# A change to a kernel

A Trainium2 kernel in raw Bass. Each change is traced through the code before it is run; then its result is given, and at the end why.

## The inputs

From the reference program:

~~~python
kernel_name = 'mk_prb_d1_jaxref_r4_e0f608'
~~~

The reference program's inputs, by name, type and shape:

~~~text
L0_attn_x: float32 [2, 2048, 512]
L0_attn_qkv_w: float32 [1536, 512]
L0_attn_qkv_norm_w: float32 [512]
L0_attn_proj_w: float32 [512, 512]
L0_attn_proj_norm_w: float32 [512]
L0_attn_norm_w: float32 [512]
L0_attn_s: float32 [16]
L0_ffn_w_gate: float32 [512, 8]
L0_ffn_w_gate_up: float32 [8, 512, 512]
L0_ffn_w_down: float32 [8, 256, 512]
L0_ffn_w_sh_gate_up: float32 [512, 2048]
L0_ffn_w_sh_down: float32 [1024, 512]
~~~

## The kernel

This version passes the check below. Parts that the changes do not touch are left out, as marked.

~~~python
from contextlib import ExitStack
import concourse.bass as bass
from concourse import mybir
ALU = mybir.AluOpType
ACT = mybir.ActivationFunctionType
AX = mybir.AxisListType
F32 = mybir.dt.float32
F16 = mybir.dt.float16
I32 = mybir.dt.int32
P = 128
DIM = 512
HEADS = 16
# ... lines 13 to 26 left out
EXPERTS = 8
TOPK = 2
FFN = 256
# ... lines 30 to 34 left out
TOKENS = 4096
SLOT_TILES = (TOKENS * TOPK // P + EXPERTS - 1 + 1) // 2 * 2
AHEAD = 4
class Ring:
    BANKS = 3
# ... lines 40 to 44 left out
    def at(cls, name, step):
# ... lines 46 to 50 left out
        q, par, last = step
        i = (cls.LAST if last else cls.STEP).index(name)
        bank = i % cls.BANKS
        here = (cls.LAST if last else cls.STEP)[:i]
# ... lines 55 to 57 left out
    def before(cls, name, step):
# ... lines 59 to 67 left out
        first = isinstance(step[0], int) and step[0] == 0 and step[1] == 0
        names = cls.FRONT if first else cls.STEP
        held = latest(names, len(names) - cls.BANKS + 1 + i % cls.BANKS)
        return held, 0 if held in cls.FRONT else -1
def build(nc, x, qkv_w, qkv_nw, proj_w, proj_nw, norm_w, s, w_gate, w_gu, w_dn, w_sgu, w_sdn, out):
    B, N, C = x.shape
    NCH = N // P
    QKV = qkv_w.shape[0]
    E = w_gate.shape[1]
    QT = QKV // P
    x_steps = x.rearrange("b (n p) c -> n p b c", p=P)
    x1_dram = nc.dram_tensor("x1_dram", [B * N, C], F32, kind="Internal").ap()
# ... lines 80 to 86 stand in the diff
    sgu = w_sgu.rearrange("(k p) (h g c) -> g h p k c", p=P, h=2, c=FFN)
    sdn = w_sdn.rearrange("(g f p) c -> g p f c", p=P, f=FT)
    setup_ctx = ExitStack()
    with ExitStack() as kept:
        def sb(ctx, name, shape, dt=F32):
            return ctx.enter_context(nc.sbuf_tensor(name, shape, dt))
        setup_sems = []
        def sem(ctx, name):
            s_ = ctx.enter_context(nc.semaphore(name))
            if ctx is setup_ctx:
                setup_sems.append(s_)
            return s_
        ident = sb(kept, "ident", [P, P])
        ones = sb(kept, "ones", [P, P])
        logits = sb(kept, "logits", [P, B, NCH, E])
        wmax = sb(kept, "wmax", [P, 4, NCH])
# ... lines 103 to 137 left out
        with setup_ctx as c:
# ... lines 139 to 200 left out
            def _(act):
                with nc.allow_non_contiguous_dma(reason="small vectors laid out as columns"):
                    act.dma_start(s_b[:], s.rearrange("(a h) -> a h", a=1).to_broadcast([P, HEADS])).then_inc(in_small, 16)
# ... lines 204 to 207 left out
                    for dst, src in ((qnw_b, qkv_nw), (nw_b, norm_w), (pnw_b, proj_nw)):
                        act.dma_start(dst[:], src.rearrange("(a h) -> a h", a=1).to_broadcast([P, DIM])).then_inc(in_small, 16)
# ... lines 210 to 230 left out
            def _(pool):
# ... lines 232 to 241 left out
                pool.affine_select(out=minus16[:], in_=minus16[:], compare_op=ALU.not_equal, fill=-1.0, base=0,
                                   pattern=[[-1, P]], channel_multiplier=1).then_inc(ident_ready, 1)
# ... lines 244 to 254 left out
            def _(v):
                steps = [0]
                def link(ins):
                    steps[0] += 1
                    ins.then_inc(dve, 1)
                    v.wait_ge(dve, steps[0])
# ... lines 261 to 288 left out
                v.tensor_reduce(gmax[:], wg[:], AX.XY, ALU.max, apply_absolute_value=True).then_inc(gmax_ready, 1)
# ... lines 290 to 315 left out
            def _(pe):
                pe.wait_ge(ident_ready, 1)
                pe.wait_ge(sums_ready, WPARTS)
                pe.matmul(tot[:], ones[:], asum[:], start=True, stop=True).then_inc(tot_ready, 1)
# ... lines 320 to 341 left out
def attention(nc, ctx, sb, sem, k):
# ... lines 343 to 346 left out
    x_steps, x1_steps, xn_steps, NCH, B = k["x_steps"], k["x1_steps"], k["xn_steps"], k["NCH"], k["B"]
    wmax, xT_dram = k["wmax"], k["xT_dram"]
# ... lines 349 to 355 left out
    with ExitStack() as c:
# ... lines 357 to 372 left out
        on = sb(c, "on", [P, B, DIM])
# ... lines 374 to 406 left out
        full = [sem(c, f"ring_full{i}") for i in range(Ring.BANKS)]
# ... lines 408 to 418 left out
        S = {n: sem(c, n) for n in names.split()}
# ... lines 420 to 447 left out
        def filled(eng, name, st):
            b, n = Ring.at(name, st)
            eng.wait_ge(full[b], n + 1)
            return ring[b]
        @block.sync
        def _(sp):
# ... lines 454 to 466 left out
            def load_weights(q, par):
                n = 2 * q + par
                for w, size, a in zip(flat, PART, START):
                    sp.dma_start(wraw[:, par, a:a + size], w[:, bass.ds(n * size, size)]).then_inc(wraw_in[par], 16)
# ... lines 471 to 502 left out
            for par in range(2):
                sp.wait_ge(xn_out[par], 16 * (NCH // 2))
                sp.wait_ge(x1_out[par], 16 * NCH)
                sp.wait_ge(xT_out[par], 16 * (NCH // 2))
# ... lines 507 to 778 left out
        def _(v):
# ... lines 780 to 782 left out
            def norm_stats(q, par):
# ... lines 784 to 790 left out
                v.tensor_scalar(ve[:, par], var, LN_EPS, None, ALU.add).then_inc(S["ve_ready"], 1)
# ... lines 792 to 796 left out
                v.tensor_scalar(hv2[:, par], hv[:, par], F32_EPS, None, ALU.add).then_inc(S["hv2_ready"], 1)
            def norm(q, par):
# ... lines 799 to 803 left out
                for u in range(B):
                    v.tensor_scalar(xn[:, par, u], xl[:, par, u], mv[:, par, u, 0:1], rstd[:, par, u:u + 1],
                                    ALU.subtract, ALU.mult).then_inc(S["xn_ready"], 1)
# ... lines 807 to 840 left out
            def weight_scales():
# ... lines 842 to 846 left out
                v.wait_ge(S["wmax_ready"], NCH)
                v.tensor_reduce(wtop[:], wmax[:], AX.X, ALU.max).then_inc(S["top_ready"], 1)
# ... lines 849 to 877 left out
            def masked_kv(u, q, par, st):
# ... lines 879 to 881 left out
                v.tensor_tensor(kvm[:, u], bank[:].rearrange("p (g e) -> p g e", g=KT),
                                bmask[:, None, :].to_broadcast([P, KT, P]), ALU.mult).then_inc(S["kvm_ready"], 1)
# ... lines 884 to 901 left out
            def second_norm(u, q, par):
# ... lines 903 to 906 left out
                v.tensor_scalar(z2[:, c1], ss2[:, c1], 1.0 / DIM, F32_EPS, ALU.mult, ALU.add).then_inc(S["z2_ready"], 1)
# ... lines 908 to 917 left out
            def residual(u, q, par, st):
# ... lines 919 to 924 left out
                v.scalar_tensor_tensor(out=x1[:, u], in0=bank[:], scalar=g2[:, c1], in1=xr[:, u],
                                       op0=ALU.mult, op1=ALU.add).then_inc(S["x1_ready"], 1)
# ... lines 927 to 982 left out
        def _(pool):
# ... lines 984 to 988 left out
            def decayed_q(q, par):
                n = 2 * q + par
                pool.wait_ge(S["q_ready"], 2 * n + 2)
                pool.tensor_tensor(qlam[:, par].rearrange("p g (u t) -> p g u t", u=B),
                                   qT[:, par].rearrange("p g (u t) -> p g u t", u=B),
                                   lamq[:, :, None, :].to_broadcast([P, KT, B, P]), ALU.mult
                                   ).then_inc(S["qlam_ready"], 1)
            def update(u, q, par):
                n = 2 * q + par
                pool.wait_ge(S["kvm_ready"], 2 * n + u + 1)
                pool.tensor_tensor(state[:, u], state[:, u], lamT[:, :, None].to_broadcast([P, KT, P]), ALU.mult
                                   ).then_inc(S["decayed"], 1)
                pool.wait_ge(S["decayed"], 2 * n + u + 1)
                pool.tensor_tensor(state[:, u], state[:, u], kvm[:, u], ALU.add).then_inc(state_ready[u], 1)
# ... lines 1003 to 1017 left out
                update(1, q, par)
            run_steps(pool, prologue, step)
            pool.wait_ge(S["top_ready"], 1)
# ... lines 1021 to 1028 stand in the diff
    TT = B * NCH
    UNITS = SLOT_TILES + AHEAD
    raw, raw_in = k["raw"], k["raw_in"]
    wscale, gate_inv, up_inv, out_inv = k["wscale"], k["gate_inv"], k["up_inv"], k["out_inv"]
# ... lines 1033 to 1035 left out
    with ExitStack() as c:
        WG = sb(c, "WG", [P, GROUPS + EXPERTS, KT, 2, 2 * FFN], F16)
        WD = sb(c, "WD", [P, GROUPS + EXPERTS, FT, 2, DIM], F16)
        posi = sb(c, "posi", [P, TOPK, TT], I32)
        slots = sb(c, "slots", [P, UNITS, 2], I32)
        unit_e = sb(c, "unit_e", [P, UNITS], I32)
# ... lines 1042 to 1044 left out
        idx = sb(c, "idx", [P, 2, 1], I32)
        xg = sb(c, "xg", [P, 2, DIM])
        idx_ready = sem(c, "idx_ready")
        xg_in = [sem(c, f"xg_in{i}") for i in range(2)]
        def index(v, q, par):
            r = 2 * q + par
            v.tensor_copy(idx[:, par], slots[:, bass.ds(r, 1), 0]).then_inc(idx_ready, 1)
        def gather(pool, q, par, passed):
            r = 2 * q + par
            wait_apart(pool, idx_ready, r + 1, passed)
            pool.indirect_dma_start(out=xg[:, par], out_offset=None, in_=xn_dram,
                                    in_offset=bass.IndirectOffsetOnAxis(ap=idx[:, par, 0:1], axis=0)
                                    ).then_inc(xg_in[par], 16)
        def at_step(a, n):
            return a[n] if isinstance(n, int) else a[bass.ds(n, 1)][0]
        def load_tokens(sp, half, par, n):
            sp.dma_start(xT[:, par], at_step(xT_dram, n)).then_inc(x_ins[half][par], 16)
            sp.dma_start(x1[:, par], at_step(x1_steps, n)).then_inc(x_ins[half][par], 16)
        def gate_up(pe, gu, x, w, tokens):
            for h in range(2):
                for f in range(FT):
                    a0 = h * FFN + f * P
                    for kk in range(KT):
                        for a, b in PASSES:
                            ins = pe.matmul(gu[:, h, f * tokens:(f + 1) * tokens],
                                            w[:, kk, b, a0:a0 + P],
                                            x[:, kk, a], start=(kk == 0 and (a, b) == PASSES[0]),
                                            stop=(kk == KT - 1 and (a, b) == PASSES[-1]))
            return ins
        def gate_up_rows(pe, gu, bank, x, w, parts):
            done = [(kk, a, b) for kk in range(KT) for a, b in PASSES]
            for i in parts:
                kk, a, b = done[i]
                ins = pe.matmul(gu[bank][:], x(kk, a), w[:, 0, kk, b, :],
                                start=(i == 0), stop=(i == len(done) - 1))
            return ins
        def down(pe, y, act_hl, w, first, last):
            for f in range(FT):
                for a, b in PASSES:
                    ins = pe.matmul(y[:], act_hl[a][:, f, :], w[:, f, b, :] if len(w.shape) == 4 else w[:, 0, f, b, :],
                                    start=(first and f == 0 and (a, b) == PASSES[0]),
# ... lines 1086 to 1091 stand in the diff
                sg = sb(c, f"sg_{half}", [P, FT, B * P])
                actv = sb(c, f"actv_{half}", [P, 2, FT, B * P])
                ah = sb(c, f"ah_{half}", [P, 2, FT, B * P], F16)
                al = sb(c, f"al_{half}", [P, 2, FT, B * P], F16)
                ys = sb(c, f"ys_{half}", [P, B, DIM])
                gu = [c.enter_context(nc.psum_tensor(f"gu{i}_{half}", [P, 2, FT * B * P], F32)) for i in range(2)]
                yp = [c.enter_context(nc.psum_tensor(f"yp{i}_{half}", [P, DIM], F32)) for i in range(2)]
                names = "gu_full act_ready sg_ready ah_ready al_ready y_full y_read sp_passed pool_passed"
                S = {x: sem(c, x) for x in names.split()}
                x_in = x_ins[half]
                y_out = [sem(c, f"y_out{i}") for i in range(B)]
                if half == 0:
                    high = sem(c, "high")
                    split = sem(c, "split")
                    room = WG[:, GROUPS + EXPERTS - 5:].rearrange("p g k s c -> p (g k s c)").bitcast(F32)
                    R, used_room = {}, 0
                    for x, shape in dict(
                            beats=[TT, EXPERTS, EXPERTS], ties=[TT, EXPERTS, EXPERTS], mx=[TT], shifted=[TT, EXPERTS],
                            pexp=[TT, EXPERTS], psum_=[TT], prec=[TT], prob=[TT, EXPERTS], rank=[TT, EXPERTS],
                            chosen=[TOPK, TT, EXPERTS], sel=[TT, EXPERTS], wsel=[TT, EXPERTS], wsum=[TT], wrecip=[TT],
# ... lines 1112 to 1118 stand in the diff
                        names_ = "abc"[:len(shape)]
                        flat_ = room[:, used_room:used_room + size]
                        R[x] = flat_ if len(shape) == 1 else flat_.rearrange(
                            f"p ({' '.join(names_)}) -> p {' '.join(names_)}", **dict(zip(names_[1:], shape[1:])))
                        used_room += size
                    over = room[:, 0:2 * TT * EXPERTS * EXPERTS]
                    R["picked"] = over[:, 0:TOPK * TT * EXPERTS].rearrange("p (k t e) -> p k t e", k=TOPK, t=TT)
                    R["pickedc"] = over[:, TOPK * TT * EXPERTS:2 * TOPK * TT * EXPERTS].rearrange(
# ... lines 1127 to 1134 stand in the diff
                    const_chain = sem(c, "const_chain")
                    shifted_ready = sem(c, "shifted_ready")
# ... lines 1137 to 1146 stand in the diff
                    gy = room[:, 0:2 * B * TOPK].rearrange("p (u i) c -> p u i c", u=B)
                    x1o = room[:, 2 * B * TOPK:2 * B * TOPK + 2 * B].rearrange("p (s u) c -> p s u c", s=2)
                    yo = xg
                    S |= {x: sem(c, x) for x in "gidx_ready ysum_ready own_ready oldsum_ready old_ready".split()}
# ... lines 1151 to 1153 left out
                def run_steps(eng, step):
                    step(0, 0, True, False)
                    step(0, 1, False, False)
                    with eng.Fori(1, HALF // 2 - 1) as q:
                        step(q, 0, False, False)
                        step(q, 1, False, False)
                    step(HALF // 2 - 1, 0, False, False)
                    step(HALF // 2 - 1, 1, False, True)
                def unit(q, par, g):
                    return GROUPS * (2 * q + par) + g
                def early(q, par):
                    return isinstance(q, int) and 2 * q + par < 2
                def pieces(g, late_only):
                    if late_only:
                        late = g - GROUPS // 2
                        return range(late * PIECES // 2, (late + 1) * PIECES // 2) if late >= 0 else ()
                    more = PIECES - GROUPS
                    return range(g + min(g, more), g + 1 + min(g + 1, more))
                block = c.enter_context(nc.Block())
                @block.sync
                def _(sp):
                    def load(q, par):
                        n = 2 * q + par
                        if half == 0 or not (isinstance(n, int) and n == 0):
                            load_tokens(sp, half, par, n + n0)
                        if half == 1:
                            sp.dma_start(x1o[:, par], at_step(x1_steps, n)).then_inc(xo_in[par], 16)
                    def raw_shared(g):
                        sp.wait_ge(split, PIECES * (g - 1))
                        load_group(sp, k, g)
                    def raw_routed(q, par):
                        e = 2 * q + par
                        wait_apart(sp, split, PIECES * (e + GROUPS - 1), S["sp_passed"])
# ... lines 1187 to 1190 left out
                    if half == 0:
                        for g in range(2, GROUPS):
                            raw_shared(g)
                    def step(q, par, first, last):
# ... lines 1195 to 1203 stand in the diff
                                sp.wait_ge(S["y_read"], B * n)
# ... lines 1205 to 1213 stand in the diff
                                dst = at_step(x1_steps, n + n0)
                            else:
                                sp.wait_ge(S["own_ready"], B * n + u + 1)
                                dst = at_step(out_steps, n + n0)
                            sp.dma_start(dst[:, u], ys[:, u]).then_inc(y_out[u], 16)
                            if half == 1:
# ... lines 1220 to 1227 stand in the diff
                            sp.wait_ge(yo_out[u], 16 * HALF)
                @block.tensor
                def _(pe):
                    if half == 0:
                        pe.wait_ge(split, PIECES)
                    pe.wait_ge(x_in[0], 32)
                    gate_up(pe, gu[0], xT[:, 0], WG[:, 0], B * P).then_inc(S["gu_full"], 1)
                    def step(q, par, first, last):
                        n = 2 * q + par
                        for g in range(GROUPS):
                            i = unit(q, par, g)
                            if not (last and g == GROUPS - 1):
                                g1 = (g + 1) % GROUPS
# ... lines 1241 to 1243 left out
                                elif half == 0 and first:
                                    pe.wait_ge(split, PIECES * (g1 + 1))
                                if not (first and g == 0):
                                    pe.wait_ge(S["act_ready"], i)
                                gate_up(pe, gu[g1 % 2], xT[:, p1], WG[:, g1], B * P).then_inc(S["gu_full"], 1)
                            pe.wait_ge(S["al_ready"], i + 1)
                            for u in range(B):
                                if g == 0 and not first:
                                    pe.wait_ge(S["y_read"], B * (n - 1) + u + 1)
                                rows = slice(u * P, (u + 1) * P)
                                ins = down(pe, yp[u], (ah[:, g % 2, :, rows], al[:, g % 2, :, rows]), WD[:, g],
                                           g == 0, g == GROUPS - 1)
                                if g == GROUPS - 1:
                                    ins.then_inc(S["y_full"], 1)
                            if half == 0 and isinstance(i, int) and i == GROUPS:
                                pe.wait_ge(sel_ready, 1)
                                pe.wait_ge(const_ready, 1)
# ... lines 1261 to 1266 stand in the diff
                    def high_part(place, b, i, gu_scale, dn_scale):
                        dst = WG[:, place, i, 0, :] if i < KT else WD[:, place, i - KT, 0, :]
                        act.activation(dst, raw[:, b, i], ACT.Copy, scale=gu_scale if i < KT else dn_scale).then_inc(high, 1)
# ... lines 1270 to 1272 left out
                            high_part(g, g % 2, i, wscale[:, 2:3], wscale[:, 3:4])
                    def high_routed(q, par, i):
                        e = 2 * q + par
                        place = e + GROUPS
                        if i == 0:
                            act.wait_ge(raw_in[par], 48 * (q + 1 + GROUPS // 2))
                        if isinstance(e, int):
                            high_part(place, par, i, wscale[:, 0:1], wscale[:, 1:2])
                            return
                        dst = WG[:, bass.ds(place, 1), i, 0, :] if i < KT else WD[:, bass.ds(place, 1), i - KT, 0, :]
                        act.activation(dst, raw[:, par:par + 1, i], ACT.Copy,
                                       scale=wscale[:, 0:1] if i < KT else wscale[:, 1:2]).then_inc(high, 1)
                    if half == 0:
                        high_group(0)
# ... lines 1287 to 1289 left out
                    def step(q, par, first, last):
                        for g in range(GROUPS):
                            i = unit(q, par, g)
# ... lines 1293 to 1297 left out
                            if half == 0:
                                if first and g < GROUPS - 2:
# ... lines 1300 to 1304 left out
                def _(v):
                    steps = [0]
                    def link(ins):
                        steps[0] += 1
                        ins.then_inc(rc, 1)
                        v.wait_ge(rc, steps[0])
                    def low_part(place, b, i, gu_scale, dn_scale):
                        w = WG[:, place, i] if i < KT else WD[:, place, i - KT]
                        v.scalar_tensor_tensor(out=w[:, 1, :], in0=raw[:, b, i], scalar=gu_scale if i < KT else dn_scale,
                                               in1=w[:, 0, :], op0=ALU.mult, op1=ALU.subtract).then_inc(split, 1)
# ... lines 1315 to 1318 left out
                    def low_routed(q, par, i):
                        e = 2 * q + par
                        v.wait_ge(high, PIECES * (e + GROUPS) + i + 1)
# ... lines 1322 to 1326 left out
                        v.scalar_tensor_tensor(out=w[:, 0, 1, :], in0=raw[:, par, i],
                                               scalar=wscale[:, 0:1] if i < KT else wscale[:, 1:2],
                                               in1=w[:, 0, 0, :], op0=ALU.mult, op1=ALU.subtract).then_inc(split, 1)
# ... lines 1330 to 1337 left out
                    def compare():
                        of, by = R["prob"][:, :, :, None], R["prob"][:, :, None, :]
                        v.wait_ge(const_ready, 1)
# ... lines 1341 to 1345 left out
                    def ranks():
# ... lines 1347 to 1349 left out
                        v.tensor_scalar(R["sel"], R["rank"], float(TOPK), None, ALU.is_lt).then_inc(sel_ready, 1)
                        v.wait_ge(sel_ready, 1)
                    def combine_weights():
                        link(v.tensor_tensor(R["wsel"], R["sel"], R["prob"], ALU.mult))
                        link(v.tensor_reduce(R["wsum"], R["wsel"], AX.X, ALU.add))
                        link(v.reciprocal(R["wrecip"], R["wsum"]))
                        link(v.tensor_tensor(R["comb"], R["wsel"], R["wrecip"][:, :, None].to_broadcast([P, TT, EXPERTS]),
                                             ALU.mult))
                    def positions():
                        v.wait_ge(counts_ready, 1)
                        link(v.tensor_copy(R["tots"], rp[:, 1, :].rearrange("p (t e) -> p t e", e=EXPERTS)))
                        a, b, d = R["tots"], R["cumA"], 1
                        while d < TT:
                            v.tensor_copy(b[:, 0:d], a[:, 0:d])
                            link(v.tensor_tensor(b[:, d:], a[:, d:], a[:, 0:TT - d], ALU.add))
                            a, b, d = b, (R["cumB"] if b is R["cumA"] else R["cumA"]), 2 * d
                        v_counts = a[:, TT - 1]
                        link(v.tensor_tensor(R["used"], v_counts[:, :, None].to_broadcast([P, EXPERTS, TT]),
                                             R["steps128"][:, None, :].to_broadcast([P, EXPERTS, TT]), ALU.is_gt))
                        link(v.tensor_reduce(R["tiles"], R["used"], AX.X, ALU.add))
                        link(v.tensor_tensor(R["before"], R["lower"],
                                             R["tiles"][:, None, :].to_broadcast([P, EXPERTS, EXPERTS]), ALU.mult))
                        link(v.tensor_reduce(R["base"], R["before"], AX.X, ALU.add))
                        v.tensor_tensor(R["ends"], R["base"], R["tiles"], ALU.add)
                        link(v.tensor_tensor(R["pos"], a[:], R["tots"], ALU.subtract))
                        link(v.tensor_tensor(R["pos"], R["pos"], rp[:, 0, :].rearrange("p (t e) -> p t e", e=EXPERTS),
                                             ALU.add))
                        link(v.tensor_scalar(R["base"], R["base"], float(P), None, ALU.mult))
                        link(v.tensor_tensor(R["pos"], R["pos"], R["base"][:, None, :].to_broadcast([P, TT, EXPERTS]),
                                             ALU.add))
                    def send():
# ... lines 1381 to 1395 stand in the diff
                                        ).then_inc(shifted_ready, 1)
                        low_group(0)
                        low_group(1)
                    def token_outputs(q, par):
                        n = 2 * q + par
                        for u in range(B):
# ... lines 1402 to 1404 left out
                            v.scalar_tensor_tensor(out=ys[:, u], in0=yp[u][:], scalar=out_inv[:, 1:2], in1=x1[:, par, u],
                                                   op0=ALU.mult, op1=ALU.add).then_inc(S["y_read"], 1)
                        if half == 1:
                            for u in range(B):
                                v.wait_ge(S["y_read"], B * n + u + 1)
                                v.wait_ge(gy_in[u], 64 * (n + 1))
                                v.tensor_tensor(ys[:, u], ys[:, u], gy[:, u, 0], ALU.add).then_inc(S["ysum_ready"], 1)
                                v.wait_ge(S["ysum_ready"], B * n + u + 1)
                                v.tensor_tensor(ys[:, u], ys[:, u], gy[:, u, 1], ALU.add).then_inc(S["own_ready"], 1)
                    def gather_places(q, par, u):
                        n = 2 * q + par
                        v.wait_ge(gy_in[u], 64 * n)
                        for i, m in enumerate((n + n0, n)):
                            col = posi[:].rearrange("p k (u n) -> p k u n", u=B)[:, :, u, bass.ds(m, 1)]
                            ins = v.tensor_copy(gidx[:, u, TOPK * i:TOPK * (i + 1)], col[:, :, 0])
                        ins.then_inc(S["gidx_ready"], 1)
                    def step(q, par, first, last):
# ... lines 1422 to 1424 left out
                        for g in range(GROUPS):
                            i = unit(q, par, g)
# ... lines 1427 to 1432 left out
                            v.tensor_tensor(al[:, g % 2], actv[:, g % 2], ah[:, g % 2], ALU.subtract
                                            ).then_inc(S["al_ready"], 1)
                            if g == 0 and not first:
                                token_outputs(*((q, 0) if par == 1 else (q - 1, 1)))
                            if half == 0:
                                if first and g < GROUPS - 2:
                                    low_group(g + 2)
                                for piece in pieces(g, early(q, par)):
                                    low_routed(q, par, piece)
                            if half == 0 and isinstance(i, int) and i < 2 * GROUPS:
# ... lines 1443 to 1449 stand in the diff
                            token_outputs(q, par)
                    run_steps(v, step)
                @block.gpsimd
# ... lines 1453 to 1460 stand in the diff
                        pool.affine_select(out=R["lower"], in_=R["lower"], compare_op=ALU.is_gt, fill=0.0, base=0,
# ... lines 1462 to 1478 stand in the diff
                    def step(q, par, first, last):
                        n = 2 * q + par
                        for u in range(B):
                            if not first:
# ... lines 1483 to 1485 left out
                            for i in range(2 * TOPK):
                                pool.indirect_dma_start(
                                    out=gy[:, u, i], out_offset=None, in_=y_dram,
                                    in_offset=bass.IndirectOffsetOnAxis(ap=gidx[:, u, i:i + 1], axis=0)).then_inc(gy_in[u], 16)
                        for u in range(B):
# ... lines 1491 to 1493 left out
                            pool.tensor_tensor(yo[:, u], x1o[:, par, u], gy[:, u, 2], ALU.add).then_inc(S["oldsum_ready"], 1)
                            pool.wait_ge(S["oldsum_ready"], B * n + u + 1)
                            pool.tensor_tensor(yo[:, u], yo[:, u], gy[:, u, 3], ALU.add).then_inc(S["old_ready"], 1)
                    run_steps(pool, step)
        def routed():
            with ExitStack() as c:
# ... lines 1500 to 1506 left out
                gu = [c.enter_context(nc.psum_tensor(f"rgu{i}", [P, 2 * FFN], F32)) for i in range(2)]
# ... lines 1508 to 1511 left out
                S = {x: sem(c, "r_" + x) for x in names.split()}
# ... lines 1513 to 1521 left out
                def _(sp):
# ... lines 1523 to 1530 left out
                    for par in range(2):
                        sp.wait_ge(y_out[par], 16 * (SLOT_TILES // 2))
                @block.gpsimd
                def _(pool):
# ... lines 1535 to 1541 left out
                    for par in range(2):
                        pool.wait_ge(xg_in[par], 16 * (SLOT_TILES // 2 + 2))
                @block.tensor
                def _(pe):
# ... lines 1546 to 1559 left out
                    gate_up_rows(pe, gu, 0, xs(0), WG[:, place(0)], range(3 * KT)).then_inc(S["gu_full"], 1)
                    def tile(q, par, first, places):
# ... lines 1562 to 1572 left out
                        gate_up_rows(pe, gu, 1 - par, xs(1 - par), WG[:, nxt], REST).then_inc(S["gu_full"], 1)
# ... lines 1574 to 1580 left out
                    def some(h, first):
# ... lines 1582 to 1613 left out
                def _(v):
# ... lines 1615 to 1618 left out
                    def x_low(q, par):
                        r = 2 * q + par
                        v.wait_ge(S["xh_ready"], r + 1)
                        v.scalar_tensor_tensor(out=xh[:, par, 1], in0=xt[:], scalar=X_SCALE, in1=xh[:, par, 0],
                                               op0=ALU.mult, op1=ALU.subtract).then_inc(S["xl_ready"], 1)
# ... lines 1624 to 1629 left out
                    def step(q, par, first):
# ... lines 1631 to 1636 left out
                        v.tensor_tensor(al[:, par], at[par][:], ah[:, par], ALU.subtract).then_inc(S["al_ready"], 1)
# ... lines 1638 to 1664 left out
~~~

## The check

Each version is built for the chip and then run in the instruction-level simulator with its race detector on. The run must end, and the outputs must be finite and agree with the reference within bounds. A version can fail by a data race, a semaphore race, a deadlock, NaN or inf, wrong values, a read of memory that it has not written, or a refusal by the build. The simulator fills memory that was never written with NaN and refuses most reads of bytes that still belong to an earlier tile.

## Change 1, to the kernel above

~~~diff
--- before.py
+++ after.py
@@ -80,7 +80,6 @@
     xn_dram = nc.dram_tensor("xn_dram", [B * N, C], F32, kind="Internal").ap()
     xT_dram = nc.dram_tensor("xT_dram", [NCH, P, KT, 2, B * P], F16, kind="Internal").ap()
     y_dram = nc.dram_tensor("y_dram", [SLOT_TILES * P, C], F32, kind="Internal").ap()
-    slot_dram = nc.dram_tensor("slot_dram", [(SLOT_TILES + AHEAD) * P, 2], I32, kind="Internal").ap()
     out_steps = out.rearrange("b (n p) c -> n p b c", p=P)
     x1_steps = x1_dram.rearrange("(b n p) c -> n p b c", b=B, p=P)
     xn_steps = xn_dram.rearrange("(b n p) c -> n p b c", b=B, p=P)
@@ -1021,8 +1020,8 @@
             pool.partition_all_reduce(wall[:], wtop[:], P, R_MAX).then_inc(S["all_ready"], 1)
 def experts(nc, sb, sem, k):
     ident, ones, logits, wmax = k["ident"], k["ones"], k["logits"], k["wmax"]
-    x1_steps, out_steps, xT_dram, xn_dram, y_dram, slot_dram = (
-        k[x] for x in "x1_steps out_steps xT_dram xn_dram y_dram slot_dram".split())
+    x1_steps, out_steps, xT_dram, xn_dram, y_dram = (
+        k[x] for x in "x1_steps out_steps xT_dram xn_dram y_dram".split())
     w_gu, w_dn, w_sgu, w_sdn, NCH, B = (k[x] for x in "w_gu w_dn w_sgu w_sdn NCH B".split())
     GROUPS = w_sdn.shape[0] // FFN
     HALF = NCH // 2
@@ -1086,6 +1085,7 @@
                                     stop=(last and f == FT - 1 and (a, b) == PASSES[-1]))
             return ins
         FIRST, REST = range(0, 6), range(6, 3 * KT)
+        PAIRS = TOPK * TT // (GROUPS * (HALF - 4))
         def shared(half):
             n0 = half * HALF
             with ExitStack() as c:
@@ -1112,7 +1112,7 @@
                             comb=[TT, EXPERTS], cumA=[TT, EXPERTS], cumB=[TT, EXPERTS], tots=[TT, EXPERTS],
                             used=[EXPERTS, TT], tiles=[EXPERTS], lower=[EXPERTS, EXPERTS], before=[EXPERTS, EXPERTS],
                             base=[EXPERTS], ends=[EXPERTS], pos=[TT, EXPERTS], posk=[TOPK, TT], unitf=[UNITS],
-                            steps128=[TT], unit_no=[UNITS], earlier=[P]).items():
+                            steps128=[TT], earlier=[P]).items():
                         size = 1
                         for d in shape:
                             size *= d
@@ -1127,8 +1127,18 @@
                         "p (k t e) -> p k t e", k=TOPK, t=TT)
                     R["passed"] = over[:, 2 * TOPK * TT * EXPERTS:2 * TOPK * TT * EXPERTS + UNITS * EXPERTS].rearrange(
                         "p (n e) -> p n e", e=EXPERTS)
-                    payload = sb(c, f"payload_{half}", [P, TOPK, TT, 2], I32)
-                    blank = sb(c, f"blank_{half}", [P, UNITS * 2], I32)
+                    tokens = sb(c, f"tokens_{half}", [P, TOPK * TT])
+                    weights = sb(c, f"weights_{half}", [P, TOPK * TT])
+                    rowi = sb(c, f"rowi_{half}", [P, TOPK * TT], I32)
+                    rowf = sb(c, f"rowf_{half}", [P, TOPK * TT])
+                    tilef = sb(c, f"tilef_{half}", [P, TOPK * TT])
+                    row_no = sb(c, f"row_no_{half}", [P, P])
+                    unit_no = sb(c, f"unit_no_{half}", [P, UNITS])
+                    late = WG[:, GROUPS + EXPERTS - 2:].rearrange("p g k s c -> p (g k s c)").bitcast(F32)
+                    at_row = xg[:].rearrange("p b (m r) -> p b m r", m=PAIRS)
+                    at_unit = late[:, 0:PAIRS * UNITS].rearrange("p (m n) -> p m n", m=PAIRS)
+                    sent = late[:, PAIRS * UNITS:5 * PAIRS * UNITS].rearrange("p (b m v n) -> p b m v n", b=2, m=PAIRS, v=2)
+                    slot_ps = c.enter_context(nc.psum_tensor("slot_ps", [P, 2, UNITS], F32))
                     rp = c.enter_context(nc.psum_tensor("rp", [P, 2, TT * EXPERTS], F32))
                     rc = sem(c, "routing_chain")
                     const_ready = sem(c, "const_ready")
@@ -1137,10 +1147,14 @@
                     pexp_ready = sem(c, "pexp_ready")
                     sel_ready = sem(c, "sel_ready")
                     counts_ready = sem(c, "counts_ready")
-                    payload_ready = sem(c, "payload_ready")
-                    blank_out = sem(c, "blank_out")
-                    slot_out = sem(c, "slot_out")
-                    slot_in = sem(c, "slot_in")
+                    row_ready = sem(c, "row_ready")
+                    tile_ready = sem(c, "tile_ready")
+                    unit_ready = sem(c, "unit_ready")
+                    sent_ready = sem(c, "sent_ready")
+                    sent_used = sem(c, "sent_used")
+                    slots_ready = sem(c, "slots_ready")
+                    zero_ready = sem(c, "zero_ready")
+                    units_ready = sem(c, "units_ready")
                 else:
                     gidx = sb(c, f"gidx_{half}", [P, B, 2 * TOPK], I32)
                     room = raw[:].rearrange("p b i c -> p (b i) c")
@@ -1195,9 +1209,6 @@
                         n = 2 * q + par
                         if half == 0:
                             raw_routed(q, par)
-                            if last:
-                                sp.wait_ge(slot_out, 16 * TOPK * TT)
-                                sp.dma_start(slots[:], slot_dram.rearrange("(a p) b -> p a b", p=P)).then_inc(slot_in, 16)
                         if not last:
                             q1, p1 = (q, 1) if par == 0 else (q + 1, 0)
                             if not first:
@@ -1205,9 +1216,6 @@
                                 if half == 1:
                                     sp.wait_ge(S["old_ready"], B * n)
                             load(q1, p1)
-                        if first and half == 0:
-                            sp.wait_ge(const_ready, 1)
-                            sp.dma_start(slot_dram.rearrange("(p a) b -> p (a b)", p=P), blank[:]).then_inc(blank_out, 16)
                         for u in range(B):
                             if half == 0:
                                 sp.wait_ge(S["y_read"], B * n + u + 1)
@@ -1220,8 +1228,6 @@
                                 sp.wait_ge(S["old_ready"], B * n + u + 1)
                                 sp.dma_start(at_step(out_steps, n)[:, u], yo[:, u]).then_inc(yo_out[u], 16)
                     run_steps(sp, step)
-                    if half == 0:
-                        sp.wait_ge(slot_in, 16)
                     for u in range(B):
                         sp.wait_ge(y_out[u], 16 * HALF)
                         if half == 1:
@@ -1261,6 +1267,19 @@
                                 flat = R["sel"].rearrange("p t e -> p (t e)")
                                 pe.matmul(rp[:, 0, :], R["earlier"], flat, start=True, stop=True)
                                 pe.matmul(rp[:, 1, :], ones[:], flat, start=True, stop=True).then_inc(counts_ready, 1)
+                            if half == 0 and isinstance(i, int) and i == 2 * GROUPS - 1:
+                                pe.wait_ge(zero_ready, 1)
+                                pe.matmul(slot_ps[:].rearrange("p b n -> p (b n)"), ones[:],
+                                          sent[:, 0, 0].rearrange("p b n -> p (b n)"), start=True, stop=False,
+                                          skip_group_check=True).then_inc(sent_used, 1)
+                            if half == 0 and not isinstance(i, int):
+                                c_ = unit(q, par, g) - 2 * GROUPS
+                                pe.wait_ge(sent_ready, c_ + 1)
+                                for m in range(PAIRS):
+                                    ins = pe.matmul(slot_ps[:].rearrange("p b n -> p (b n)"), at_row[:, g % 2, m],
+                                                    sent[:, g % 2, m].rearrange("p b n -> p (b n)"), start=False, stop=False,
+                                                    skip_group_check=True)
+                                ins.then_inc(sent_used, 1)
                     run_steps(pe, step)
                 @block.scalar
                 def _(act):
@@ -1381,15 +1400,22 @@
                         whole = [P, TOPK, TT, EXPERTS]
                         v.tensor_tensor(R["picked"], R["chosen"], R["pos"][:, None].to_broadcast(whole), ALU.mult)
                         link(v.tensor_tensor(R["pickedc"], R["chosen"], R["comb"][:, None].to_broadcast(whole), ALU.mult))
-                        v.tensor_reduce(payload[:].bitcast(F32)[:, :, :, 1], R["pickedc"], AX.X, ALU.add)
+                        v.tensor_reduce(weights[:].rearrange("p (k t) -> p k t", k=TOPK), R["pickedc"], AX.X, ALU.add)
                         link(v.tensor_reduce(R["posk"], R["picked"], AX.X, ALU.add))
-                        v.tensor_copy(posi[:], R["posk"]).then_inc(payload_ready, 1)
+                        link(v.tensor_copy(posi[:], R["posk"]))
+                        link(v.tensor_single_scalar(rowi[:], posi[:].rearrange("p k t -> p (k t)"), P - 1,
+                                                    ALU.bitwise_and))
+                        v.tensor_copy(rowf[:], rowi[:]).then_inc(row_ready, 1)
+                        v.wait_ge(row_ready, 1)
+                        link(v.tensor_tensor(tilef[:], R["posk"].rearrange("p k t -> p (k t)"), rowf[:], ALU.subtract))
+                        v.tensor_scalar(tilef[:], tilef[:], 1.0 / P, None, ALU.mult).then_inc(tile_ready, 1)
                     def unit_experts():
                         full = [P, UNITS, EXPERTS]
                         link(v.tensor_tensor(R["passed"], R["ends"][:, None, :].to_broadcast(full),
-                                             R["unit_no"][:, :, None].to_broadcast(full), ALU.is_le))
+                                             unit_no[:, :, None].to_broadcast(full), ALU.is_le))
                         link(v.tensor_reduce(R["unitf"], R["passed"], AX.X, ALU.add))
-                        v.tensor_scalar(unit_e[:], R["unitf"], float(EXPERTS - 1), float(GROUPS), ALU.min, ALU.add)
+                        v.tensor_scalar(unit_e[:], R["unitf"], float(EXPERTS - 1), float(GROUPS), ALU.min, ALU.add
+                                        ).then_inc(units_ready, 1)
                     if half == 0:
                         link(v.tensor_reduce(R["mx"], lg, AX.X, ALU.max))
                         v.tensor_tensor(R["shifted"], lg, R["mx"][:, :, None].to_broadcast([P, TT, EXPERTS]), ALU.subtract
@@ -1443,7 +1469,10 @@
                                 (probabilities, compare, compare_equal, ranks, combine_weights, positions, send,
                                  unit_experts)[i]()
                             if half == 0 and last and g == 1:
-                                v.wait_ge(slot_in, 16)
+                                v.wait_ge(sent_used, TOPK * TT // PAIRS + 1)
+                                v.tensor_copy(slots[:].bitcast(F32)[:, :, 1], slot_ps[:, 1])
+                                v.tensor_copy(slots[:, :, 0], slot_ps[:, 0]).then_inc(slots_ready, 1)
+                                v.wait_ge(slots_ready, 1)
                                 index(v, 0, 0)
                                 index(v, 0, 1)
                         if last:
@@ -1453,8 +1482,7 @@
                 def _(pool):
                     if half == 0:
                         pool.memset(R["earlier"], 1.0)
-                        pool.memset(R["lower"], 1.0)
-                        pool.memset(blank[:], 0).then_inc(const_chain, 1)
+                        pool.memset(R["lower"], 1.0).then_inc(const_chain, 1)
                         pool.wait_ge(const_chain, 1)
                         pool.affine_select(out=R["earlier"], in_=R["earlier"], compare_op=ALU.is_gt, fill=0.0, base=0,
                                            pattern=[[1, P]], channel_multiplier=-1)
@@ -1462,17 +1490,38 @@
                                            pattern=[[1, EXPERTS], [-1, EXPERTS]], channel_multiplier=0)
                         pool.iota(R["steps128"], [[P, TT]], base=0, channel_multiplier=0,
                                   allow_small_or_imprecise_dtypes=True)
-                        pool.iota(R["unit_no"], [[1, UNITS]], base=0, channel_multiplier=0,
+                        pool.iota(unit_no[:], [[1, UNITS]], base=0, channel_multiplier=0,
                                   allow_small_or_imprecise_dtypes=True)
-                        pool.iota(payload[:, :, :, 0], [[0, TOPK], [NCH * P, B], [P, NCH]], base=0, channel_multiplier=1
-                                  ).then_inc(const_ready, 1)
-                        pool.wait_ge(payload_ready, 1)
-                        pool.wait_ge(blank_out, 16)
-                        for kk in range(TOPK):
-                            for t in range(TT):
-                                pool.indirect_dma_start(
-                                    out=slot_dram, out_offset=bass.IndirectOffsetOnAxis(ap=posi[:, kk, t:t + 1], axis=0),
-                                    in_=payload[:, kk, t, :], in_offset=None).then_inc(slot_out, 16)
+                        pool.iota(row_no[:], [[1, P]], base=0, channel_multiplier=0,
+                                  allow_small_or_imprecise_dtypes=True)
+                        pool.iota(tokens[:], [[0, TOPK], [NCH * P, B], [P, NCH]], base=0, channel_multiplier=1,
+                                  allow_small_or_imprecise_dtypes=True).then_inc(const_ready, 1)
+                        pool.wait_ge(tile_ready, 1)
+                        pool.wait_ge(units_ready, 1)
+                        pool.memset(sent[:, 0, 0], 0.0).then_inc(zero_ready, 1)
+                        def place_pairs(q, par, g):
+                            chunk = GROUPS * (2 * (q - 1) + par) + g
+                            some, b = bass.ds(PAIRS * chunk, PAIRS), g % 2
+                            wide = [P, PAIRS, UNITS]
+                            if g == 0 and par == 0:
+                                pool.wait_ge(sent_used, chunk + 1)
+                            else:
+                                pool.wait_ge(sent_used, chunk)
+                            pool.tensor_tensor(at_row[:, b], row_no[:, None, :].to_broadcast([P, PAIRS, P]),
+                                               rowf[:, some][:, :, None].to_broadcast([P, PAIRS, P]), ALU.is_equal)
+                            pool.tensor_tensor(at_unit[:], unit_no[:, None, :].to_broadcast(wide),
+                                               tilef[:, some][:, :, None].to_broadcast(wide), ALU.is_equal
+                                               ).then_inc(unit_ready, 1)
+                            pool.wait_ge(unit_ready, chunk + 1)
+                            pool.tensor_tensor(sent[:, b, :, 0], at_unit[:],
+                                               tokens[:, some][:, :, None].to_broadcast(wide), ALU.mult)
+                            pool.tensor_tensor(sent[:, b, :, 1], at_unit[:],
+                                               weights[:, some][:, :, None].to_broadcast(wide), ALU.mult
+                                               ).then_inc(sent_ready, 1)
+                        with pool.Fori(1, HALF // 2 - 1) as q:
+                            for par in range(2):
+                                for g in range(GROUPS):
+                                    place_pairs(q, par, g)
                         for par in range(2):
                             gather(pool, 0, par, S["pool_passed"])
                         return
~~~

### Trace

1. Diff inventory.
 - `slot_dram` and its unpacking go.
 - `PAIRS` is added.
 - `unit_no` leaves `room`, which shifts `earlier`.
 - `payload` and `blank` go. `tokens`, `weights`, `rowi`, `rowf`, `tilef`, `row_no`, `unit_no` arrive. Views `late`, `at_unit`, `sent` lie over `WG`, and `at_row` over `xg`. PSUM `slot_ps` is new.
 - Four semaphores go and eight arrive.
 - SP loses the `slots` load, the `blank` store and the `slot_in` wait.
 - PE gains a zeroing matmul and PAIRS matmuls per loop unit.
 - V gains `rowi`, `rowf`, `tilef`, `units_ready` and the copies out of `slot_ps`.
 - Pool replaces the 64 scatters by `place_pairs`.

2. Sizes. SLOT_TILES = (64+8)//2*2 = 72, so UNITS = 76. TT = 4096/128 = 32. With B = 2, NCH = 16 and HALF = 8. `pieces` splits PIECES = KT+FT = 6 in halves over g - GROUPS//2, which fits GROUPS = 4. PAIRS = 64//(4*4) = 4. The loop `Fori(1, 3)` gives q = 1, 2, two parities and four groups: 16 chunks of 4 pairs, covering all 64. These are units 8 to 23.

3. PSUM. `gu` is [P, 2, 512] F32, 4 KiB, twice: 4 banks. `yp` takes 2, `rp` 2 KiB takes 1, and `slot_ps` 608 bytes takes 1. The total is 8, exactly full. It fits, and one matmul writes 152 columns inside one bank.

4. Accumulation. The zeroing matmul has start=True over all 128 rows and 152 columns; the others use start=False. No other tensor shares that bank, so no other group clears its bits. V reads after `sent_used` >= 64//4+1 = 17, the initial one plus 16 chunks. No PE write to this bank follows. Closed.

5. Meaning. `at_row` is the stationary [pair partition, row], `sent` the moving [v, unit], so out[row, v, unit] holds token and weight. Position = 128*tile + row matches the old "(a p)" layout. Unfilled slots become token 0, weight 0. Every slot is written, so no NaN arises. `rowi` masks an int32 with 127, and `tilef` = (pos-row)/128 is exact. `posk` and `posi` are linked before use.

6. Could PE and Pool deadlock? PE at unit 7 waits `zero_ready`, which needs `units_ready` from V at unit 7. V needs unit 7's `gu_full`, issued in unit 6. Nothing there needs PE past the wait. Chunk 0: Pool waits `sent_used` 1 and PE waits `sent_ready` 1. Chunk 1: Pool waits 1. Chunk 8: Pool waits 9, meaning chunks 0 to 7 are done; PE chunk 7 needs only `sent_ready` 8. Chunk 15: Pool waits 15, meaning chunks 0 to 13 are done. No cycle. b = g%2 equals chunk parity, so the `sent[b]` and `at_row[b]` overwrites follow their PE reads.

7. `xg` as `at_row`: the gathers overwrite it only after `idx_ready`, which V raises after `sent_used` >= 17. All PE reads have completed. Closed by `wait_ge(sent_used, TOPK * TT // PAIRS + 1)`.

8. `late` at its start. One WG place is 4*2*512*2 = 8192 bytes = 2048 F32. `late` is places 10 and 11. `at_unit` is F32 0 to 303, `sent[0]` 304 to 911, `sent[1]` 912 to 1519, all inside place 10. `room` starts at place 7, so late[0] is room[6144], where later R entries lie. The memset of `sent[:, 0, 0]` waits `tile_ready` and `units_ready`, after the last V routing operation, and PE's reads of `sel` and `earlier` precede `counts_ready`. That end is ordered.

9. `late` at its other end: who overwrites place 10? `high_routed` and `low_routed` write place e + GROUPS with e = 2q+par, so step 6 (q = 3, par = 0) writes place 10. At g = 0, `pieces(0, False)` = range(0, 2). In F32 offsets, high piece 0 writes 0..255, low piece 0 writes 256..511, high piece 1 writes 512..767, low piece 1 writes 768..1023. At g = 1, piece 2 writes 1024..1535. So `at_unit` meets piece 0, and `sent[1]` (from 912) meets low piece 1 and piece 2.

10. Is chunk 15 finished before those writes? PE in unit 23 (g = 3 of step 5) issues `gate_up(...).then_inc(S["gu_full"], 1)` for unit 24, giving 25. It then waits `al_ready` 24, does the downs with `y_full`, and only then does `pe.wait_ge(sent_ready, c_ + 1)` with 16 and the chunk 15 matmuls. Thus `gu_full` = 25 proves only that chunk 14 was consumed, since its matmuls precede that gate_up. It says nothing of Pool's chunk 15 or of the matmuls reading `sent[1]`.

11. What do the writers wait for? `high_routed` at i == 0 waits `raw_in[par]`, fed by SP, whose `raw_routed` waits `split`. Neither is connected with `sent_ready` or `sent_used`. The ACT lines before the pieces in `step` are left out; unit 24 needs its gate/up result, which is `gu_full` 25. V at unit 24 does `al`, then `token_outputs(2, 1)`, reading `yp` whose last `y_full` comes from unit 23's down, still before chunk 15's matmuls. `low_routed` waits `high`. The new semaphore `sent_used` is waited on only by Pool and by V at `last and g == 1`, which is step 7, after all of place 10 is written.

12. Does some indirect path exist? PE's first increment after chunk 15, other than `sent_used`, is `gu_full` 26 in unit 24's iteration, which serves unit 25. That would order g = 1's piece 2, but not g = 0's pieces. Pool raises only `unit_ready`, `sent_ready` and `zero_ready` in this span, and only PE and Pool wait on those. So at least two pairs stay unordered. ACT's write of WG[:, 10, 0, 0, :] competes with Pool's chunk 15 `at_unit` write and reads. V's low piece 1 over 912..1023 competes with Pool's write of `sent[1]` and PE's read of it. Chunk 14's `sent[0]` against high piece 1 is ordered by `gu_full` 25.

13. Remaining places. Removing the SP waits with `slot_dram` leaves no waiter behind. `const_chain` still gives 1. `row_no`, `tokens` and `unit_no` are complete by `const_ready`; V passes that before raising `tile_ready`, and Pool waits for it. GpSimd touches only SBUF. `is_equal` and multiply on F32 are ordinary elementwise work. SBUF grows by about 1 KiB net; the total cannot be formed.

14. Weighing. Arithmetic, counts and banks hold up. The fault is at the hand-over of place 10 between chunk 15 and expert 6's weight split: two engines write bytes that Pool and PE may still use, with no printed wait between them. In time Pool may well run ahead, so values could come out right, but the accesses are unordered and a race detector should report them. Left-out ACT and V lines are the only doubt, and they cannot name the new semaphores. The forecast is a data race.

Verdict before the run: it fails with a data race (chance of passing: 20 in 100).

### Result

The version was refused by the build.

~~~text
AssertionError: tensor_tensor on nc.gpsimd: is_equal with in0 dt.float32, in1 dt.float32 and out dt.float32 has no Pool-engine datapath: with a floating-point out the Pool engine runs only pow, or add, subtract and mult on floating-point inputs (neuron-cc: NCC_IBIR766 "the Pool engine only supports pow/add/subtract/mult for float TensorTensor", or NCC_IXCG966 / NCC_IXCG083 when in0 is a 32- or 64-bit integer); use nc.vector.tensor_tensor
  line 1693, in experts: shared(0)
  line 1481, in shared: @block.gpsimd
  line 1524, in _: place_pairs(q, par, g)
  line 1510, in place_pairs: pool.tensor_tensor(at_row[:, b], row_no[:, None, :].to_broadcast([P, PAIRS, P]),
~~~

## Trying a fix

The message refuses `is_equal` with float32 inputs and output on `nc.gpsimd`; its stack names the `at_row` compare in `place_pairs`, which the change added. The `at_unit` compare beneath it has the same form and would be refused next. As `tensor_tensor` calls, both 0/1 masks need an engine that can compare floats in that instruction. VectorE can, and it already steps through units 8 to 23; Pool can keep its float `mult` work. VectorE must wait until PE has read the old `at_row` and Pool the old `at_unit`. The overlap found in steps 9 to 12 also needs a cure: `late` begins in place 10, rewritten from unit 24, before chunk 15 is ordered. The views need 5*4*76 = 1520 F32, so place 11, 2048 F32, holds them and is not rewritten until unit 28.

~~~diff
--- before.py
+++ after.py
@@ -1135,5 +1135,5 @@
                     row_no = sb(c, f"row_no_{half}", [P, P])
                     unit_no = sb(c, f"unit_no_{half}", [P, UNITS])
-                    late = WG[:, GROUPS + EXPERTS - 2:].rearrange("p g k s c -> p (g k s c)").bitcast(F32)
+                    late = WG[:, GROUPS + EXPERTS - 1:].rearrange("p g k s c -> p (g k s c)").bitcast(F32)
                     at_row = xg[:].rearrange("p b (m r) -> p b m r", m=PAIRS)
                     at_unit = late[:, 0:PAIRS * UNITS].rearrange("p (m n) -> p m n", m=PAIRS)
@@ -1461,4 +1461,18 @@
                             if g == 0 and not first:
                                 token_outputs(*((q, 0) if par == 1 else (q - 1, 1)))
+                            if half == 0 and not isinstance(i, int):
+                                chunk = unit(q, par, g) - 2 * GROUPS
+                                some, b = bass.ds(PAIRS * chunk, PAIRS), g % 2
+                                wide = [P, PAIRS, UNITS]
+                                if g == 0 and par == 0:
+                                    v.wait_ge(sent_used, chunk + 1)
+                                else:
+                                    v.wait_ge(sent_used, chunk)
+                                v.wait_ge(sent_ready, chunk)
+                                v.tensor_tensor(at_row[:, b], row_no[:, None, :].to_broadcast([P, PAIRS, P]),
+                                                rowf[:, some][:, :, None].to_broadcast([P, PAIRS, P]), ALU.is_equal)
+                                v.tensor_tensor(at_unit[:], unit_no[:, None, :].to_broadcast(wide),
+                                                tilef[:, some][:, :, None].to_broadcast(wide), ALU.is_equal
+                                                ).then_inc(unit_ready, 1)
                             if half == 0:
                                 if first and g < GROUPS - 2:
@@ -1508,9 +1522,4 @@
                             else:
                                 pool.wait_ge(sent_used, chunk)
-                            pool.tensor_tensor(at_row[:, b], row_no[:, None, :].to_broadcast([P, PAIRS, P]),
-                                               rowf[:, some][:, :, None].to_broadcast([P, PAIRS, P]), ALU.is_equal)
-                            pool.tensor_tensor(at_unit[:], unit_no[:, None, :].to_broadcast(wide),
-                                               tilef[:, some][:, :, None].to_broadcast(wide), ALU.is_equal
-                                               ).then_inc(unit_ready, 1)
                             pool.wait_ge(unit_ready, chunk + 1)
                             pool.tensor_tensor(sent[:, b, :, 0], at_unit[:],
~~~

No float compare is left in `place_pairs`. `sent_used` guards `at_row`, `sent_ready` guards `at_unit`, and `unit_ready` hands both on. VectorE's chunk depends only on earlier PE and Pool chunks, so no cycle appears. Place 11 meets only the tail of `earlier`, which PE reads before `counts_ready`, and `gu_full` should order its rewrite after chunk 15. Remaining risks are the SBUF total, the register use of the new dynamic slices on VectorE, and left-out lines. Chance of passing: 70 in 100.

The patched version passed the check.

The run confirms that the compares build on VectorE and that the patched version meets the check in the simulator; it was not run on a chip. The patch cures the refusal. The move of `late` was not tested alone, so the run does not prove the place 10 overlap real. That `gu_full` orders the rewrite of place 11 after chunk 15 rests on ACT and V lines that are left out. VectorE takes the compares over from Pool, and with one `at_unit` they wait for the previous chunk's multiplies. Pool's kept `sent_used` waits are redundant behind `unit_ready`.

## Why change 1 failed

The message supplies the rule: with a floating-point output, a Pool `tensor_tensor` is limited to pow, or to add, subtract and mult on floating-point inputs. The two writes of `sent` use `ALU.mult` and were never at fault. Before the change, the slots were placed by indirect DMAs from Pool, which need no compare, and the routing compares ran on VectorE.

On a chip. The build refuses this version, so no program exists and nothing reaches a chip.

The trace in hindsight. Step 13 went wrong: "`is_equal` and multiply on F32 are ordinary elementwise work." It checked that GpSimd stays out of PSUM, but assumed that every ALU operation exists there. In the printed kernel, Pool's `tensor_tensor` calls use only `ALU.mult` and `ALU.add`, while tensor compares such as `is_gt` run on `v`. That contrast was a cue, though the rule itself had to be known. Step 2 described only the `late_only` branch of `pieces`; the other branch, which step 9 uses, gives the four groups 2, 2, 1 and 1 pieces.

Steps 9 to 12 named a race over WG place 10 between chunk 15 and expert 6's split. No run tested it in this version, since the build stopped first. The patched version moves the views to place 11, which leaves place 10 out of the matter but does not show that the race was real. A race could only be reported after a successful build, so step 14 ranked it ahead of a question that comes earlier.

To carry over. When a change puts `tensor_tensor` on the Pool engine, check the ALU operation together with the input and output dtypes: a compare with a floating-point output is refused by the build, and that comes before any race.
